# A change to a kernel

A Trainium2 kernel in raw Bass. Each change is traced through the code before it is run; then its result is given, and at the end why.

## The inputs

The reference program's inputs, by name, type and shape:

~~~text
L0_attn_hidden_states: float32 [4, 512, 1024]
L0_attn_W_in: float32 [4096, 1024]
L0_attn_conv_w: float32 [2048, 4]
L0_attn_conv_b: float32 [2048]
L0_attn_Wx: float32 [96, 2048]
L0_attn_dt_ln_w: float32 [64]
L0_attn_b_ln_w: float32 [16]
L0_attn_c_ln_w: float32 [16]
L0_attn_Wdt: float32 [2048, 64]
L0_attn_dt_bias: float32 [2048]
L0_attn_A: float32 [2048, 16]
L0_attn_D_param: float32 [2048]
L0_attn_W_out: float32 [1024, 2048]
L0_ffn_W: float32 [1024, 1024]
L0_ffn_b: float32 [1024]
L0_ffn_A: float32 [64, 1024]
L0_ffn_B: float32 [1024, 64]
L0_ffn_gate_w: float32 [4, 1024]
L0_ffn_gate_b: float32 [4]
~~~

## The kernel

This version passes the check below. Parts that the changes do not touch are left out, as marked.

~~~python
from contextlib import ExitStack
import concourse.bass as bass
from concourse import mybir
F32 = mybir.dt.float32
F32R = mybir.dt.float32r
ALU = mybir.AluOpType
ACT = mybir.ActivationFunctionType
AX = mybir.AxisListType
P = 128
MIXER_EPS = 1e-6
LN_EPS = 1e-5
LORA_RANKS = (8, 16, 32, 64)
NSEQ, T, H, D, N, R = 4, 512, 1024, 2048, 16, 64
TT, HT, DT = T // P, H // P, D // P
GT = 4
NG = DT // GT
S = R + 2 * N
KC = 4
NR = len(LORA_RANKS)
WK = 4
C = R + NR
F_TILE, ROUTE_TILE, DT_TILE, TILES = 2 * DT, 2 * DT + HT, 2 * DT + HT + 1, 2 * DT + HT + 1 + NG
IN_HEAD = range(DT)
def pool_of(tile):
    return "dt" if DT_TILE <= tile < TILES else "split"
def rest_of(tile):
    return "dt_rest" if DT_TILE <= tile < TILES else "w_low"
def low_of(b, k):
    return "x_low" if b else "x_first", (b, k)
UNITS = [(b, g, n) for b in range(NSEQ) for g in range(NG) for n in range(N)]
PER_SEQ = NG * N
BANKS, SCRATCH, RAW, SPLIT = 3, 4, 4, 4
U_SILU = 4
DECAYS, TURNED, DRIVES = 3, 2, 3
GATES_BEFORE = (4, 12, 12, 4)
GATES_LAST = (4, 0, 6, 4)
TURN_FIRST, ADD_FIRST = 60, 4
OUT_PARTS = [(range(2 * GT), range(2 * GT, DT))] + [(range(DT),)] * (NSEQ - 2) + [(range(2 * GT),)]
LAST, OUT_ROWS, HALVES = NSEQ - 1, range(2 * GT, DT), H // T
ENGINES = ("PE", "DVE", "ACT", "POOL", "SP")
FREE_IN, DUE_EARLIER = 3, 8
def added(s, tt):
    if UNITS[s][2] == 0:
        return [(("first", (s, tt)), ("first", (s, tt)))]
    return [(("add", (s, tt)), ("add", (s, tt))), (("scale", (s, tt)), ("sum", (s, tt)))]
def drive_of(s, t):
    return "drive" if s or t >= GT // 2 else "drive_begun", s
def y_low_of(k):
    return "y_rest" if k < OUT_ROWS[GT] else "y_low", k
def u_done(b, j):
    return "u_silu", (b, j | (U_SILU - 1))
def any_of(names):
    return tuple(names) if len(names) > 1 else names[0]
def turn_read(s, tt):
    return any_of([read for read, _ in added(s, tt)])
def summed(s, tt):
    return any_of([end for _, end in added(s, tt)])
class Once:
    def __init__(self, engine):
        self.engine, self.reached = engine, {}
    def wait_ge(self, semaphore, value):
        if self.reached.get(id(semaphore), 0) < value:
            self.engine.wait_ge(semaphore, value)
            self.reached[id(semaphore)] = value
class Plan:
    TABLES = {"decay": "exp", "route_exp": "exp", "u_silu": "silu", "g_silu": "silu", "softplus": "softplus", "ssm_sqrt": "sqrt",
              "ln1_sqrt": "sqrt", "ln2_sqrt": "sqrt", "or_table": "sqrt", "or_sqrt": "sqrt", "fr_table": "sqrt", "fr_sqrt": "sqrt"}
    CHANGE = 1.28
    DELAY = {"PE": 0.25, "DVE": 0.13, "ACT": 0.13, "POOL": 0.15, "SP": 2.0}
    def __init__(self):
        self.pieces, self.work = {}, {e: [] for e in ENGINES}
        self.count, self.total = {}, {}
        self.pools = {"bank": BANKS, "scratch": SCRATCH, "raw": RAW, "split": SPLIT, "dt": 1, "scaled": 1}
        self.place, self.before, self.prior, self.rival = {}, {}, {}, {}
        self.weights = []
    def put(self, engine, due, us, stage, key, needs=(), take=(), give=(), spare=0, kb=0, ahead_of=None):
        assert (stage, key) not in self.pieces, (stage, key)
        self.pieces[stage, key] = dict(engine=engine, due=due, us=us, name=(stage, key), needs=list(needs), take=list(take),
                                       give=list(give), spare=spare, kb=kb, order=len(self.pieces), ahead_of=ahead_of)
    def either(self, add, scale):
        self.rival[add], self.rival[scale] = (scale, 2), (add, 1)
    def done_way(self, names):
        return next(name for name in ([names] if names in self.pieces else names) if name in self.count)
    def arrange(self):
        def e_of(name):
            return self.pieces[name]["engine"]
        left = {name: 0 for name in self.pieces}
        then = {name: [] for name in self.pieces}
        to_give = {}
        for name, piece in self.pieces.items():
            for need in set(piece["needs"]):
                left[name] += 1
                for way in [need] if need in self.pieces else need:
                    then[way].append(name)
            for what in piece["give"]:
                to_give[what] = to_give.get(what, 0) + 1
        queues = {pool: sorted((p["due"], p["order"]) for p in self.pieces.values() if any(x == pool for x, _ in p["take"]))
                  for pool in ("raw", "split", "dt")}
        free = {pool: [(i, None, None) for i in range(size)] for pool, size in self.pools.items()}
        ready = {e: [] for e in ENGINES}
        at = {e: 0.0 for e in ENGINES}
        now, dma, ends, finished, wanted, table = 0.0, 0.0, [], 0, len(self.pieces), None
        for name, piece in self.pieces.items():
            if left[name] == 0:
                ready[piece["engine"]].append((piece["due"], piece["order"], name))
        while finished < wanted:
            for e in ENGINES:
                for entry in sorted(ready[e]) if at[e] <= now else []:
# ... lines 109 to 113 left out
                    if on and (at[on] > now + FREE_IN or any(due < entry[0] - DUE_EARLIER for due, _, _ in ready[on])):
                        continue
                    ready[e].remove(entry)
                    if entry[2] in self.rival:
                        lost, pieces = self.rival[entry[2]]
                        wanted -= pieces
                        for other in ENGINES:
                            ready[other] = [x for x in ready[other] if x[2] != lost]
                    for pool, holder in piece["take"]:
                        if pool in queues:
                            queues[pool].pop(0)
                        i, prior, by = free[pool].pop(0)
                        self.place[pool, holder], self.before[pool, holder], self.prior[pool, holder] = i, prior, by
# ... lines 127 to 145 left out
            while ends and ends[0][0] <= now:
                _, _, name, issued = ends.pop(0)
                finished += not issued
                for follower in then[name]:
                    if issued != (e_of(name) == "PE" == e_of(follower)):
                        continue
                    left[follower] -= 1
                    if left[follower] == 0:
                        piece = self.pieces[follower]
                        ready[piece["engine"]].append((piece["due"], piece["order"], follower))
                for pool, holder in [] if issued else self.pieces[name]["give"]:
                    to_give[pool, holder] -= 1
                    if to_give[pool, holder] == 0:
                        free[pool].append((self.place[pool, holder], name, holder))
        self.span = now
def make_plan():
    plan = Plan()
    put = plan.put
    uses = {}
    def raw_weight(what, due, last, kb=256):
        n = uses[what] = uses.get(what, 0) + 1
        w = (what, n)
        plan.weights.append(dict(kind="raw", what=what, free=last, key=w))
        put("SP", due, 0.35, "raw_load", ("raw", w), take=[("raw", w)], kb=kb)
        return w
    def split_weight(what, due, last):
        n = uses[what] = uses.get(what, 0) + 1
        w, keep, pool = (what, n), 2 if what[0] in IN_HEAD or what[0] >= TILES else 1, pool_of(what[0])
        plan.weights.append(dict(kind="split", what=what, free=last, key=w, keep=keep))
        if n > keep:
            put("SP", due - 3, 0.35, "w_load", w, [("w_store", (what, keep))], take=[(pool, w)], kb=512 if pool == "split" else 128)
            return w, ("w_load", w)
        part, rest = 1.0 if what[0] < ROUTE_TILE or what[0] >= TILES else 0.5, rest_of(what[0])
        put("SP", due - 6, 0.35, "raw_load", ("w", w), take=[("raw", w)], kb=256 * part)
        put("ACT", due - 4, 0.13 + 0.4 * part, "w_high", w, [("raw_load", ("w", w))], take=[(pool, w)])
        put("POOL" if pool == "split" else "DVE", due - 3, 0.23 + part if pool == "split" else 0.35, rest, w, [("w_high", w)], give=[("raw", w)])
        if n == keep:
            put("SP", due, 0.35, "w_store", w, [(rest, w)], give=[(pool, w)], kb=512 if pool == "split" else 128)
        return w, (rest, w)
    def split_ahead(what, due):
        uses[what], w = 1, (what, 1)
        plan.weights.append(dict(kind="split", what=what, free=("w_store", w), key=w, keep=1))
        put("SP", due - 6, 0.35, "raw_load", ("w", w), take=[("raw", w)], kb=128)
        put("ACT", due - 4, 0.33, "w_high", w, [("raw_load", ("w", w))], take=[("dt", w)])
        put("DVE", due - 3, 0.35, "dt_rest", w, [("w_high", w)], give=[("raw", w)])
        put("SP", due, 0.35, "w_store", w, [("dt_rest", w)], give=[("dt", w)], kb=128)
    def split_product(stage, key, tile, due, needs, scratch):
        s = key[0]
        if stage == "route_mm" and s == LAST:
            source = lambda k: [("xr_low", (tt, k // GT)) for tt in range(TT)]
        else:
            source = (lambda k: [("x1_low", (s, k))]) if stage in ("f_mm", "route_mm") else (lambda k: [low_of(s, k)])
        for k in range(HT):
            if k % WK == 0:
                w, there = split_weight((tile, k // WK), due + k * 0.3, (stage, (*key, k + WK - 1)))
            put("PE", due + k * 0.3, 0.69, stage, (*key, k), [there, *source(k), *(needs if k == 0 else [(stage, (*key, k - 1))])],
                take=[("bank", (stage, key))] if k == 0 else scratch if k == HT - 1 else [],
                give=[("split", w)] if k % WK == WK - 1 else [], spare=1 if k == 0 else 0)
    def products(b, k):
        return [(stage, (b, j, k)) for stage in ("u_mm", "g_mm") for j in range(DT)]
    def u_job(b, j, due):
        key = (b, j)
        split_product("u_mm", key, j, due, [], [])
        put("ACT", due + 3, 0.69, "u_tap", key, [("u_mm", (b, j, HT - 1)), ("consts", 0)] + (
            [("o_mm", (b - 2, h, DT - 1)) for h in range(HT)] if b > 1 else []))
        put("DVE", due + 3.5, 2.18, "u_conv", key, [("u_tap", key)], give=[("bank", ("u_mm", key))])
        if j % U_SILU == U_SILU - 1:
            put("ACT", due + 4, 0.6 * U_SILU, "u_silu", key, [("u_conv", (b, i)) for i in range(j - U_SILU + 1, j + 1)])
        return 8 * 0.69
    def g_job(b, j, due):
        key = (b, j)
        late = [("delta_mm", (0, 0, GT - 1))] if b == 0 and j < GATES_BEFORE[0] else []
        split_product("g_mm", key, DT + j, due, late, [("scratch", ("g", key))])
        put("ACT", due + 3, 0.5, "g_copy", key, [("g_mm", (b, j, HT - 1))], give=[("bank", ("g_mm", key))])
        if j % 2:
            put("ACT", due + 4, 1.2, "g_silu", key, [("g_copy", (b, i)) for i in (j - 1, j)])
            for i in (j - 1, j):
                put("SP", due + 4, 0.35, "g_store", (b, i), [("g_silu", key)], give=[("scratch", ("g", (b, i)))], kb=256)
        return 8 * 0.69
# ... lines 225 to 267 left out
    def y_job(b, g, t, due):
        key, last = (b, g, t), UNITS.index((b, g, N - 1))
        put("SP", due - 3, 0.35, "g_load", key, [("g_store", (b, g * GT + t)), ("drive", last)],
            take=[("scratch", ("y", key))], spare=1, kb=256)
        put("PE", due - TURN_FIRST, 0.45, "y_turn", key, [summed(last, tt) for tt in range(TT)],
            take=[("bank", ("y_turn", key))],
            give=[("bank", ("state", i)) for i in range(TURNED)] if last == len(UNITS) - 1 and t == 0 else [])
        put("DVE", due + 0.3, 0.655, "y_skip", key, [("y_turn", key), ("du", (b, g, 1))], give=[("bank", ("y_turn", key))])
        put("POOL", due + 2, 1.23, "y_gate", key, [("g_load", key), ("y_skip", key)], give=[("scratch", ("y", key))])
    def turn_back(name, key, due, needs):
        put("ACT", due, 0.56, name + "_copy", key, needs, give=[("bank", (name + "_mm", key))])
        put("PE", due + 1, 0.45, name + "_turn", key, [(name + "_copy", key)], take=[("bank", (name + "_turn", key))],
            give=[("scratch", (name, key))])
        put("DVE", due + 1.5, 0.585, name + "_add", key, [(name + "_turn", key), ("rows_load", key[0])] + (
            [("x1_turn", (key[0], i)) for i in range(HT)] if name == "f" else []), give=[("bank", (name + "_turn", key))])
    def out_job(s, h, part, due):
        key, tiles = (s, h, part), OUT_PARTS[s][part]
        late = [("f_mm", (s - 1, HT - 1, HT - 1))] if s == LAST else []
        for k in tiles:
            last = ("o_mm", (s, h, k | (WK - 1)))
            if k % WK == 0:
                w = raw_weight(("w_out", h, k // WK), due + 0.4 * (k - tiles[0]) - 4, last)
            put("PE", due + 0.4 * (k - tiles[0]), 0.86, "o_mm", (s, h, k), [("raw_load", ("raw", w))] + (
                [("o_mm", (s, h, k - 1))] if k > tiles[0] else [("y_gate", (s, j // GT, j % GT)) for j in tiles] + late),
                take=[("bank", ("o_mm", key))] if k == tiles[0] else [("scratch", ("o", key))] if k == tiles[-1] else [],
                give=[("raw", w)] if k % WK == WK - 1 else [], spare=1 if k == tiles[0] else 0)
        turn_back("o", key, due + 0.4 * len(tiles), [("o_mm", (s, h, tiles[-1]))])
    def ffn_job(s, h, due):
        split_product("f_mm", (s, h), F_TILE + h, due, [], [])
        put("PE", due + 3, 0.46, "f_lora", (s, h), [("lora_low", s), ("f_mm", (s, h, HT - 1))], take=[("scratch", ("f", (s, h)))])
        turn_back("f", (s, h), due + 3.5, [("f_lora", (s, h))])
    def norm(name, s, due):
        added = [("o_add", (s, h, part)) for h in range(HT) for part in range(len(OUT_PARTS[s]))] if name == "ln1" else [
            ("f_add", (s, h)) for h in range(HT)]
        for i in range(TT):
            put("DVE", due + 0.1 * i, 1.4, name + "_stats", (s, i), added)
        ready = [(name + "_stats", (s, i)) for i in range(TT)] + (
            [("ln1_norm", (s, i)) for i in range(TT)] if name == "ln2" else [("ln2_norm", (s - 1, i)) for i in range(TT)] if s else [])
        put("ACT", due + 0.6, 0.5, name + "_sqrt", s, ready)
        put("DVE", due + 0.7, 0.2, name + "_rstd", s, [(name + "_sqrt", s)])
        put("ACT", due + 0.75, 0.7, name + "_bias", s, [(name + "_rstd", s)])
        for i in range(TT):
            put("ACT", due + 0.8 + 0.1 * i, 1.1, name + "_norm", (s, i), [(name + "_bias", s)])
    def norm_row(name, tt, due, table):
        for half in range(HALVES):
            put("DVE", due, 0.57 + 0.25 * half, name + "_stats", (tt, half), [(name + "_add", (tt, half))] + [(name + "_stats", (tt, 0))] * half)
        put("ACT", due + 0.1, 0.3, name + "_sqrt", tt, [(name + "_stats", (tt, 1)), table])
        put("DVE", due + 0.1, 0.4, name + "_rstd", tt, [(name + "_sqrt", tt)])
        put("ACT", due + 0.2, 0.6, name + "_norm", tt, [(name + "_rstd", tt)])
        put("DVE", due + 0.2, 0.5, name + "_vnorm", tt, [(name + "_rstd", tt)])
# ... lines 318 to 328 left out
        for tt, half, k in order:
# ... lines 330 to 338 left out
        for tt in range(TT):
# ... lines 340 to 357 left out
        for tt in range(TT):
# ... lines 359 to 367 left out
    def x1_job(s, h, due):
        key = (s, h)
        old = products(s + 1, h)
        put("PE", due, 0.45, "x1_turn", key, [*[("ln1_norm", (s, i)) for i in range(TT)], *old], take=[("bank", ("x1_turn", key))])
        put("ACT", due + 0.3, 0.59, "x1_high", key, [("x1_turn", key), *old])
        put("DVE", due + 0.6, 0.585, "x1_low", key, [("x1_high", key)], give=[("bank", ("x1_turn", key))])
        return 0.45
# ... lines 375 to 421 left out
    def load_x(b, due):
        for k in range(HT):
            old = [("f_mm", (b - 2, h, k)) for h in range(HT)] + [("route_mm", (b - 2, 0, k))] if b > 1 else products(0, k) if b else []
            put("SP", due - 4 + 0.1 * k, 0.35, "raw_load", ("x", (b, k)), take=[("raw", (b, k))], kb=256)
            put("ACT", due + 0.1 * k, 0.62, "x_high", (b, k), [("raw_load", ("x", (b, k))), *old])
            put("POOL" if b else "DVE", due + 0.1 * k, 1.28 if b else 0.69, *low_of(b, k), [("x_high", (b, k))],
                give=[("raw", (b, k))])
# ... lines 429 to 442 left out
        due = 4 * PER_SEQ * (s + 2) - 40
        for tt in range(TT):
# ... lines 445 to 447 left out
    for s, (b, g, n) in enumerate(UNITS):
# ... lines 449 to 454 left out
            for half in range(2 if g else 0):
                delta_job(b, g, half, q - 4 * N + 16 * half + 8)
            for t in range(GT):
                y_job(b, g, t, q + 4 * N + 4)
        if s == 0:
            put("POOL", q - 8.2, 2.35, "drive_begun", s, [("fetch", s), ("du", (b, g, 0)), ("lora_rest", 0)] + [("x_first", (0, k)) for k in range(HT)])
        put("POOL", q - 8, 4.56 if s else 2.35, "drive", s, [("fetch", s), ("du", (b, g, 1))] + ([] if s else [("drive_begun", 0)]) + (
            [("turn", (s - DRIVES, tt)) for tt in range(TT)] if s >= DRIVES else [("lora_rest", 0)] + [("x_first", (0, k)) for k in range(HT)]))
        for t in range(GT):
            i = GT * s + t
            put("ACT", i - DECAYS - 0.5, 0.605, "decay", (s, t), [("softplus", (b, g, t // 2))] + (
                [("scan", divmod(i - DECAYS, GT))] if i >= DECAYS else []))
            put("DVE", i, 1.13, "scan", (s, t), [drive_of(s, t), ("decay", (s, t))],
                give=[("bank", ("decay", i % DECAYS))] if i >= GT * len(UNITS) - DECAYS else [])
        for tt in range(TT):
            i = TT * s + tt
            turned = [("turn", (s, tt)), ("ssm_norm", b)]
            put("PE", i + 4 - TURN_FIRST, 0.45, "turn", (s, tt), [("scan", (s, GT - 1)), *([] if i else [("ssm_norm", 0)])] + (
                [turn_read(*divmod(i - TURNED, TT))] if i >= TURNED else []))
            if n == 0:
                put("ACT", i + 5 - ADD_FIRST, 0.575, "first", (s, tt), turned + (
                    [("y_turn", (*UNITS[s - 1][:2], t)) for t in range(GT)] if s else []))
                continue
            put("DVE", i + 5 - ADD_FIRST, 0.645, "add", (s, tt), [*turned, summed(s - 1, tt)])
# ... lines 479 to 487 left out
def build_mixer_ffn(nc, ins, out):
    x_rows, x_cols = ins["x_rows"], ins["x_cols"]
    plan = make_plan()
    place, before, count = plan.place, plan.before, plan.count
    with ExitStack() as ctx:
        def sbuf(name, shape, dtype=F32):
            return ctx.enter_context(nc.sbuf_tensor(name, shape, dtype))
        def psum(name, shape):
            return ctx.enter_context(nc.psum_tensor(name, shape, F32))
        def sem(name):
            return ctx.enter_context(nc.semaphore(name))
        b_rows_dram = nc.dram_tensor("b_rows", [NSEQ, N, T], F32, kind="Internal").ap()
        split_dram = nc.dram_tensor("w_split", [TILES, HT // WK, P, 2, WK * P], F32, kind="Internal").ap()
        gates_dram = nc.dram_tensor("gates", [NSEQ, DT, P, T], F32, kind="Internal").ap()
        with ExitStack() as later:
            def rounded(name, shape):
                return later.enter_context(nc.sbuf_tensor(name, shape, F32R))
# ... lines 505 to 513 left out
        du = sbuf("delta_u", [P, GT, T])
        b_bcast = [sbuf(f"b_bcast{i}", [P, T]) for i in range(2)]
        drive = [sbuf(f"drive{i}", [P, GT, T]) for i in range(DRIVES)]
# ... lines 517 to 519 left out
        raw = [sbuf(f"w_raw{i}", [P, WK * P]) for i in range(RAW)]
        split = [sbuf(f"w_split{i}", [P, 2, WK * P], F32R) for i in range(SPLIT)]
# ... lines 522 to 542 left out
        dt_rest = sbuf("dt_rest", [P, T], F32R)
# ... lines 544 to 556 left out
        DMAS = ("raw_load", "x_load", "w_load", "w_store", "g_store", "g_load", "rows_load", "rows_store", "b_store", "fetch", "consts", "wf_load", "bias_load")
        signal = {stage: sem(f"{stage}_done") for stage in plan.total if stage not in DMAS}
# ... lines 559 to 572 left out
        def f_weight(k):
            return f_early[:, k, :, :] if k < WK else f_late[k - WK][:, :, :]
        def y_high_of(j):
            return y_high[j // GT - OUT_ROWS[0] // GT][:, j % GT, :]
        ffn_bias = y_acc[:, 0:HALVES, :].rearrange("p a t -> p (a t)")
        def ssm_rows(b):
            bank = banks[place["bank", ("ssm_mm", b)]] if b else state_banks[0]
            return bank[:, 0:TT * S].rearrange("p (a s) -> p a s", a=TT), bank[:, TT * S:TT * (S + N)].rearrange("p (a s) -> p a s", a=TT)
        def route_bank(s):
            bank, at = banks[place["bank", ("route_rows", s)]], TT * C
            score, prob = (bank[:, at + i * TT * NR:at + (i + 1) * TT * NR].rearrange("p (a r) -> p a r", a=TT) for i in range(2))
            return bank[:, 0:at].rearrange("p (a c) -> p a c", a=TT), score, prob, bank[:, at + 2 * TT * NR:at + (2 * NR + 1) * TT]
        def by_rank(holder):
            return scratch[place["scratch", holder]][:, :].rearrange("p (a r) -> p a r", a=TT)
        def slot(w):
            return dt_slot if pool_of(w[0][0]) == "dt" else split[place["split", w]]
        def slot_prior(w):
            return plan.prior[pool_of(w[0][0]), w]
        def load_sem(w):
            return dt_loaded if pool_of(w[0][0]) == "dt" else split_loaded[place["split", w]]
        def store_sem(w):
            return dt_stored if pool_of(w[0][0]) == "dt" else split_stored[place["split", w]]
        landed, stores, raised = {}, {}, {}
        for _, stage, key in plan.work["SP"]:
# ... lines 597 to 618 left out
            raised[id(to)] = raised.get(id(to), 0) + by
            landed[stage, key] = (to, raised[id(to)])
        def read(s, tt):
            return done(*plan.done_way(turn_read(s, tt)))
        def in_sum(s, tt):
            return done(*plan.done_way(summed(s, tt)))
        def x_first(k):
            return drive[1 + k // GT][:, k % GT, :]
        def done(stage, key):
            return landed[stage, key] if (stage, key) in landed else (signal[stage], count[stage, key])
        consts = [(conv_w[:, :, :], ins["conv_w"]), (conv_b[:, :], ins["conv_b"]), (a_sb[:, :, :], ins["A"]),
                  (dt_bias[:, :], ins["dt_bias"]), (d_param[:, :], ins["D_param"]),
                  (dt_ln_w[0:R, :], ins["dt_ln_w"]), (dt_ln_w[R:P, :], ins["dt_ln_w"]),
# ... lines 632 to 634 left out
        CONSTS = 16 * len(consts)
        kept_at = {w["what"]: w["keep"] for w in plan.weights if w["kind"] == "split"}
# ... lines 637 to 639 left out
        for w in plan.weights:
            if w["kind"] == "raw":
                raw_of.setdefault(w["free"], []).append(w["key"])
        def cols_of(tile):
            return (C, 2) if tile == ROUTE_TILE else (GT // 2 * P // WK, 1) if pool_of(tile) == "dt" else (P, 2)
        def k_tiles(buffer, cols=P):
            return buffer[:, 0:WK * cols].rearrange("p (k m) -> p k m", k=WK)
        block = ctx.enter_context(nc.Block())
        @block.sync
        def _(engine):
            e = Once(engine)
            def load_consts():
                for dst, src in consts:
                    engine.dma_start(dst, src).then_inc(const_loaded, 16)
            for _, stage, key in plan.work["SP"]:
# ... lines 655 to 658 left out
                elif stage == "raw_load":
# ... lines 660 to 667 left out
                    elif kind == "w":
                        (tile, half), _ = what
                        ks = slice(half * WK, (half + 1) * WK)
                        if tile >= TILES:
                            engine.dma_start(to[:, :], ins["w_out_rows"][:, half, (tile - TILES) * T:(tile - TILES + 1) * T]).then_inc(arrived, 16)
                            continue
                        if tile < F_TILE:
# ... lines 675 to 679 left out
                        else:
                            src = ins["w_dt"][:, 2 * (tile - DT_TILE) + half, :, :]
                        engine.dma_start(k_tiles(to, cols_of(tile)[0]), src).then_inc(arrived, 16)
                    elif what[0][0] == "w_out":
                        _, h, i = what[0]
                        engine.dma_start(k_tiles(to), ins["w_out"][h][:, i * WK:(i + 1) * WK, :]).then_inc(arrived, 16)
                    else:
                        i = what[0][1]
                        engine.dma_start(k_tiles(to, S), ins["w_x"][:, i * WK:(i + 1) * WK, :]).then_inc(arrived, 16)
                elif stage == "w_store":
                    pair = slot(key)
                    e.wait_ge(*done(rest_of(key[0][0]), key))
                    cols, planes = cols_of(key[0][0])
                    engine.dma_start(split_dram[key[0]][:, 0:planes, 0:WK * cols],
                                     pair[:, 0:planes, 0:WK * cols].bitcast(F32)).then_inc(store_sem(key), 16)
                elif stage == "w_load":
                    pair = slot(key)
                    e.wait_ge(*done("w_store", (key[0], kept_at[key[0]])))
                    prior = slot_prior(key)
                    if prior is not None:
                        e.wait_ge(*done(*last_read[prior]))
                        if ("w_store", prior) in landed:
                            e.wait_ge(*done("w_store", prior))
                    cols, planes = cols_of(key[0][0])
                    engine.dma_start(pair[:, 0:planes, 0:WK * cols].bitcast(F32),
                                     split_dram[key[0]][:, 0:planes, 0:WK * cols]).then_inc(load_sem(key), 16)
                elif stage == "g_store":
                    i = place["scratch", ("g", key)]
# ... lines 708 to 720 left out
                elif stage == "fetch":
                    b, g, n = UNITS[key]
                    e.wait_ge(*done("b_store", b))
                    if key > 1:
                        e.wait_ge(*done("drive", key - 2))
                    engine.dma_start(b_bcast[key % 2][:, :], b_rows_dram[b, n, :].partition_broadcast(P)).then_inc(b_loaded[key % 2], 16)
                elif stage == "wf_load":
                    i, h = key
                    e.wait_ge(*done("w_store", ((F_TILE + h, i), 1)))
                    if i == 0:
                        for x in range(HT):
                            e.wait_ge(*done("o_mm", (LAST - 1, x, DT - 1)))
                    else:
                        for s in range(len(UNITS) - DRIVES, len(UNITS)):
                            for tt in range(TT):
                                e.wait_ge(*done("turn", (s, tt)))
                    for k in range(WK):
                        src = split_dram[F_TILE + h, i][:, :, k * P:(k + 1) * P]
# ... lines 739 to 760 left out
        def _(engine):
            e = Once(engine)
            def bank_of(stage, key):
                if before["bank", (stage, key)] is not None:
                    e.wait_ge(*done(*before["bank", (stage, key)]))
                return banks[place["bank", (stage, key)]]
            def turned(bank, tiles):
                for i, tile in enumerate(tiles):
                    last = engine.transpose(bank[0:tile.shape[1], i * P:(i + 1) * P], tile, identity[:, :])
                return last
            e.wait_ge(identity_made, 1)
            e.wait_ge(halves_zeroed, 2)
            for _, stage, key in plan.work["PE"]:
                if stage == "turn":
                    s, tt = key
                    e.wait_ge(*done("scan", (s, GT - 1)))
                    i = TT * s + tt
                    if i == 0:
                        e.wait_ge(*done("ssm_norm", 0))
                    if i >= TURNED:
                        e.wait_ge(*read(*divmod(i - TURNED, TT)))
                    states = drive[s % DRIVES]
                    turned(state_banks[i % TURNED], [states[:, t, tt * P:(tt + 1) * P] for t in range(GT)]).then_inc(signal["turn"])
                elif stage in ("u_mm", "g_mm", "f_mm", "route_mm"):
                    b, j, k = key
                    cols = C if stage == "route_mm" else P
                    bank = banks[place["bank", (stage, (b, j))]][0:cols, :]
                    if k == 0:
                        bank_of(stage, (b, j))
                    w = slot_of[stage, (b, j, k | (WK - 1))]
                    e.wait_ge(*done("w_low" if w[1] <= kept_at[w[0]] else "w_load", w))
                    high, low = (k_tiles(slot(w)[:, i, :], cols) for i in range(2))
                    if stage == "route_mm" and b == LAST:
                        for tt in range(TT):
                            e.wait_ge(*done("xr_low", (tt, k // GT)))
                    else:
                        e.wait_ge(*(done("x1_low", (b, k)) if stage in ("f_mm", "route_mm") else done(*low_of(b, k))))
# ... lines 798 to 820 left out
                    tile = k_tiles(raw[place["raw", w]])
                    engine.matmul(bank[:, :], tile[:, k % WK, :], chan[s % 2][:, k, :], start=(k == tiles[0]),
                                  stop=(k == tiles[-1])).then_inc(signal["o_mm"])
                elif stage in ("o_turn", "f_turn"):
# ... lines 825 to 827 left out
                    cols = scratch[place["scratch", (name, key)]]
                    turned(bank, [cols[:, tt * P:(tt + 1) * P] for tt in range(TT)]).then_inc(signal[stage])
                elif stage == "y_turn":
                    b, g, t = key
# ... lines 832 to 835 left out
                elif stage == "delta_mm":
                    b, g, t = key
                    bank = bank_of(stage, key)
                    w = slot_of["delta_mm", (b, g, t | 1)]
                    e.wait_ge(*done("dt_rest" if w[1] <= kept_at[w[0]] else "w_load", w))
                    e.wait_ge(*done("dt_low", b))
                    both = slot(w)[:, 0, t % 2 * P:(t % 2 + 1) * P]
                    engine.matmul(bank[:, :], both, dt_cols[:, :], start=True, stop=False)
                    engine.matmul(bank[:, :], both, dt_rest[:, :], start=False, stop=True).then_inc(signal["delta_mm"])
                elif stage == "ssm_mm":
                    b, tt = key
# ... lines 847 to 854 left out
                                m = engine.matmul(dst[:, a, :], chan[0][:, k, a * P:(a + 1) * P], k_tiles(raw[place["raw", w]], S)[:, k % WK, :],
                                                  start=(k == 0 and a == 0), stop=(k == DT - 1 and a == TT - 1))
# ... lines 857 to 866 left out
                                          k_tiles(raw[place["raw", w]], S)[:, k % WK, :], start=(k == 0), stop=(k == DT - 1))
# ... lines 868 to 872 left out
                elif stage == "ssm_turn_b":
                    bank = bank_of(stage, key)
                    e.wait_ge(*done("ssm_norm", key))
                    turned(bank, [b_narrow[:, tt, :] for tt in range(TT)]).then_inc(signal[stage])
                elif stage == "or_mm":
                    tt, half, k = key
                    if k == OUT_ROWS[0]:
                        bank_of(stage, (tt, half))
                    bank, w = banks[place["bank", ("or_mm", (tt, half))]], slot_of["or_mm", (TT - 1, half, k)]
                    high, low = (y[:, tt * P:(tt + 1) * P] for y in (y_high_of(k), y_rest[:, k, :]))
                    e.wait_ge(*done("w_low", w))
                    e.wait_ge(*done(*y_low_of(k)))
                    engine.matmul(bank[:, :], high, slot(w)[:, 0, :], start=(k == OUT_ROWS[0]), stop=False)
                    engine.matmul(bank[:, :], low, slot(w)[:, 0, :], start=False, stop=False)
                    engine.matmul(bank[:, :], high, slot(w)[:, 1, :], start=False, stop=(k == DT - 1)).then_inc(signal["or_mm"])
                elif stage == "xr_turn":
                    tt, q = key
# ... lines 890 to 893 left out
                elif stage == "fr_mm":
# ... lines 895 to 904 left out
                    engine.matmul(bank[:, :], low, w_high, start=False, stop=False)
                    engine.matmul(bank[:, :], high, w_rest, start=False, stop=False).then_inc(signal["fr_mm"])
                elif stage == "fr_lora":
                    tt, half = key
# ... lines 909 to 933 left out
        def _(engine):
# ... lines 935 to 937 left out
            engine.memset(ln_eps[:, :], LN_EPS).then_inc(eps_set)
            engine.memset(dt_rest[R:P, :].bitcast(F32), 0.0).then_inc(halves_zeroed)
            engine.memset(lora_rest[0:R, :].bitcast(F32), 0.0).then_inc(halves_zeroed)
            for _, stage, key in plan.work["DVE"]:
                if stage == "scan":
# ... lines 943 to 945 left out
                    e.wait_ge(*done("decay", key))
                    engine.tensor_tensor_scan(state, decay[(GT * s + t) % DECAYS][:, :], state, 0.0, ALU.mult, ALU.add).then_inc(signal["scan"])
                elif stage == "add":
                    s, tt = key
                    b, g, n = UNITS[s]
                    c, bank = c_rows[b % 2][:, tt, n:n + 1], state_banks[(TT * s + tt) % TURNED]
                    e.wait_ge(*done("turn", key))
                    e.wait_ge(*done("ssm_norm", b))
                    e.wait_ge(*in_sum(s - 1, tt))
                    engine.scalar_tensor_tensor(y_acc[:, tt, :], bank[:, :], c, y_acc[:, tt, :],
                                                ALU.mult, ALU.add).then_inc(signal["add"])
                elif stage == "u_conv":
                    b, j = key
# ... lines 959 to 968 left out
                elif stage == "dt_low":
                    e.wait_ge(*done("dt_cols", key))
                    if key:
                        for t in range(GT):
                            e.wait_ge(*done("delta_mm", (key - 1, NG - 1, t)))
                    engine.scalar_tensor_tensor(dt_rest[0:R, :], banks[place["bank", ("ssm_turn_dt", key)]][0:R, :], dt_ln_w[0:R, :],
                                                dt_cols[0:R, :].bitcast(F32), ALU.mult, ALU.subtract).then_inc(signal["dt_low"])
                elif stage == "dt_rest":
                    pair = dt_slot[R:P, 0, :]
                    e.wait_ge(*done("w_high", key))
                    engine.tensor_tensor(pair, raw[place["raw", key]][R:P, 0:GT // 2 * P], pair.bitcast(F32),
                                         ALU.subtract).then_inc(signal["dt_rest"])
                elif stage == "lora_low":
                    e.wait_ge(*done("lora_cols", key))
# ... lines 983 to 985 left out
                    engine.tensor_tensor(lora_rest[R:P, :], banks[place["bank", ("route_turn", key)]][R:P, :],
                                         lora_cols[R:P, :].bitcast(F32), ALU.subtract).then_inc(signal["lora_low"])
                elif stage == "lora_rest":
                    e.wait_ge(*done("lora_high", 0))
                    engine.tensor_tensor(lora_b[0:R, :], drive[0][0:R, 0:H // T, :].rearrange("p a t -> p (a t)"),
                                         lora_b[0:R, :].bitcast(F32), ALU.subtract).then_inc(signal["lora_rest"])
                elif stage == "y_skip":
                    b, g, t = key
                    j = g * GT + t
                    u, bank = chan[b % 2][:, j, :], banks[place["bank", ("y_turn", key)]]
                    e.wait_ge(*done("y_turn", key))
                    e.wait_ge(*done("du", (b, g, 1)))
                    engine.scalar_tensor_tensor(u, u, d_param[:, j:j + 1], bank[:, :], ALU.mult, ALU.add).then_inc(signal["y_skip"])
                elif stage in ("o_add", "f_add"):
                    s, h = key[:2]
# ... lines 1001 to 1006 left out
                    bank = banks[place["bank", (stage[0] + "_turn", key)]]
                    engine.tensor_tensor(dst, bank[:, :].rearrange("p (a q) -> p a q", a=TT), dst, ALU.add).then_inc(signal[stage])
                elif stage in ("ln1_stats", "ln2_stats"):
                    s, tt = key
                    for h in range(HT):
                        if stage == "ln2_stats":
                            e.wait_ge(*done("f_add", (s, h)))
                        for part in range(len(OUT_PARTS[s]) if stage == "ln1_stats" else 0):
                            e.wait_ge(*done("o_add", (s, h, part)))
                    for i in range(H // 512):
                        engine.bn_stats(ln_stats[:, tt, i, :], rows[:, tt, i * 512:(i + 1) * 512]).then_inc(vector_chain)
# ... lines 1018 to 1023 left out
                elif stage == "y_low":
                    e.wait_ge(*done("y_high", key))
                    y = chan[LAST % 2][:, key, :]
                    engine.tensor_tensor(y_rest[:, key, :], y, y_high_of(key).bitcast(F32), ALU.subtract).then_inc(signal["y_low"])
                elif stage in ("or_add", "fr_add"):
                    tt, half = key
# ... lines 1030 to 1038 left out
                    bank = banks[place["bank", (stage[:2] + "_mm", key)]]
                    engine.tensor_tensor(dst, bank[:, :], dst, ALU.add).then_inc(signal[stage])
                elif stage in ("or_stats", "fr_stats"):
                    tt, half = key
# ... lines 1043 to 1058 left out
                elif stage in ("or_vnorm", "fr_vnorm"):
                    e.wait_ge(*done(stage[:2] + "_rstd", key))
                    half = rows[:, key, T:H]
                    engine.tensor_scalar(half, half, ln_rstd[:, key:key + 1], ln_shift[:, key:key + 1], ALU.mult, ALU.add).then_inc(signal[stage])
                elif stage == "xr_low":
                    tt, q = key
                    bank = banks[place["bank", ("xr_turn", key)]][:, :].rearrange("p (a c) -> p a c", a=GT)
                    e.wait_ge(*done("xr_high", key))
                    high, low = (x[:, q * GT:(q + 1) * GT, tt * P:(tt + 1) * P] for x in (cols_high, cols_low))
                    engine.tensor_tensor(low, bank, high.bitcast(F32), ALU.subtract).then_inc(signal["xr_low"])
                elif stage == "x_first":
                    b, k = key
# ... lines 1071 to 1104 left out
                    engine.tensor_tensor(c, c_normed, c_ln_w[:, :].unsqueeze(1).broadcast_to([P, TT, N]), ALU.mult).then_inc(signal["ssm_norm"])
# ... lines 1106 to 1163 left out
            def scratch_of(holder):
                prior = before["scratch", holder]
                if prior is not None:
                    e.wait_ge(*done(*prior))
                return scratch[place["scratch", holder]]
            def products_done(b, k):
                for stage in ("u_mm", "g_mm"):
                    for j in range(DT):
                        e.wait_ge(*done(stage, (b, j, k)))
# ... lines 1173 to 1375 left out
                    tiles = slice(0, GT // 2) if stage == "drive_begun" else slice(0 if key else GT // 2, GT)
# ... lines 1377 to 1411 left out
                    engine.tensor_tensor(pair[:, 1, 0:cols], raw[place["raw", key]][:, 0:cols], pair[:, 0, 0:cols].bitcast(F32),
                                         ALU.subtract).then_inc(signal["w_low"])
# ... lines 1414 to 1425 left out
                    engine.tensor_tensor(cols_low[:, k, :], raw[place["raw", key]][:, :], cols_high[:, k, :].bitcast(F32),
                                         ALU.subtract).then_inc(signal["x_low"])
                else:
                    raise AssertionError(stage)
def kernel(**inputs):
# ... lines 1431 to 1433 left out
    P = 128
# ... lines 1435 to 1437 left out
    D = g["L0_attn_W_out"].shape[1]
    R = g["L0_attn_dt_ln_w"].shape[0]
    def lhs_tiles(w):
        m, k = w.shape
        return w.reshape(m // P, P, k // P, P).transpose(0, 3, 2, 1)
    def by_partition(v):
        return np.moveaxis(v.reshape(-1, P, *v.shape[1:]), 0, 1)
    def twice(w):
        return np.concatenate([w, w], axis=0)
# ... lines 1447 to 1471 left out
    ins = {k[3:]: nc.dram_tensor(k, v.shape, mybir.dt.from_np(v.dtype), kind="ExternalInput").ap()
           for k, v in arrays.items()}
    out = nc.dram_tensor("out", x.shape, F32, kind="ExternalOutput").ap()
# ... lines 1475 to 1478 left out
~~~

## The check

Each version is built for the chip and then run in the instruction-level simulator with its race detector on. The run must end, and the outputs must be finite and agree with the reference within bounds. A version can fail by a data race, a semaphore race, a deadlock, NaN or inf, wrong values, a read of memory that it has not written, or a refusal by the build. The simulator fills memory that was never written with NaN and refuses most reads of bytes that still belong to an earlier tile. The race detector takes semaphore waits and drains, with what follows from them, as order. Queue order serves between TensorE's matmuls and transposes, except in the row-tile case below; on another engine it does not order a compute instruction's write after an earlier compute instruction's read, whatever the distance. It also counts as data races, when nothing orders them, two engines on one PSUM bank and 32-partition quadrant, reads included; two matmuls from different row tiles of one tiling mode into one bank and quadrant; and two Pool instructions in which different Q7 cores both read or both write the same 16 partitions, the cores being counted from each operand's start partition. A wait on an engine's compute instruction covers its earlier compute instructions. Most reads of SBUF or PSUM bytes last written under another tensor's name are refused, padding included.

## Change 1, to the kernel above

~~~diff
--- before.py
+++ after.py
@@ -23,8 +23,8 @@
 IN_HEAD = range(DT)
 def pool_of(tile):
     return "dt" if DT_TILE <= tile < TILES else "split"
-def rest_of(tile):
-    return "dt_rest" if DT_TILE <= tile < TILES else "w_low"
+def rest_of(w):
+    return [("dt_rest", w)] if DT_TILE <= w[0][0] < TILES else [("w_low", w), ("w_rest", w)]
 def low_of(b, k):
     return "x_low" if b else "x_first", (b, k)
 UNITS = [(b, g, n) for b in range(NSEQ) for g in range(NG) for n in range(N)]
@@ -79,6 +79,8 @@
                                        give=list(give), spare=spare, kb=kb, order=len(self.pieces), ahead_of=ahead_of)
     def either(self, add, scale):
         self.rival[add], self.rival[scale] = (scale, 2), (add, 1)
+    def one_of(self, left, right):
+        self.rival[left], self.rival[right] = (right, 1), (left, 1)
     def done_way(self, names):
         return next(name for name in ([names] if names in self.pieces else names) if name in self.count)
     def arrange(self):
@@ -93,13 +95,13 @@
                 for way in [need] if need in self.pieces else need:
                     then[way].append(name)
             for what in piece["give"]:
-                to_give[what] = to_give.get(what, 0) + 1
+                to_give[what] = to_give.get(what, 0) + (name[0] != "w_rest")
         queues = {pool: sorted((p["due"], p["order"]) for p in self.pieces.values() if any(x == pool for x, _ in p["take"]))
                   for pool in ("raw", "split", "dt")}
         free = {pool: [(i, None, None) for i in range(size)] for pool, size in self.pools.items()}
         ready = {e: [] for e in ENGINES}
         at = {e: 0.0 for e in ENGINES}
-        now, dma, ends, finished, wanted, table = 0.0, 0.0, [], 0, len(self.pieces), None
+        now, dma, ends, finished, wanted, table, lost_ways = 0.0, 0.0, [], 0, len(self.pieces), None, set()
         for name, piece in self.pieces.items():
             if left[name] == 0:
                 ready[piece["engine"]].append((piece["due"], piece["order"], name))
@@ -117,6 +119,7 @@
                     if entry[2] in self.rival:
                         lost, pieces = self.rival[entry[2]]
                         wanted -= pieces
+                        lost_ways.add(lost)
                         for other in ENGINES:
                             ready[other] = [x for x in ready[other] if x[2] != lost]
                     for pool, holder in piece["take"]:
@@ -150,7 +153,7 @@
                     if issued != (e_of(name) == "PE" == e_of(follower)):
                         continue
                     left[follower] -= 1
-                    if left[follower] == 0:
+                    if left[follower] == 0 and follower not in lost_ways:
                         piece = self.pieces[follower]
                         ready[piece["engine"]].append((piece["due"], piece["order"], follower))
                 for pool, holder in [] if issued else self.pieces[name]["give"]:
@@ -175,13 +178,18 @@
         if n > keep:
             put("SP", due - 3, 0.35, "w_load", w, [("w_store", (what, keep))], take=[(pool, w)], kb=512 if pool == "split" else 128)
             return w, ("w_load", w)
-        part, rest = 1.0 if what[0] < ROUTE_TILE or what[0] >= TILES else 0.5, rest_of(what[0])
+        part, rest = 1.0 if what[0] < ROUTE_TILE or what[0] >= TILES else 0.5, any_of(rest_of(w))
         put("SP", due - 6, 0.35, "raw_load", ("w", w), take=[("raw", w)], kb=256 * part)
         put("ACT", due - 4, 0.13 + 0.4 * part, "w_high", w, [("raw_load", ("w", w))], take=[(pool, w)])
-        put("POOL" if pool == "split" else "DVE", due - 3, 0.23 + part if pool == "split" else 0.35, rest, w, [("w_high", w)], give=[("raw", w)])
+        if pool == "split":
+            put("POOL", due - 3, 0.23 + part, "w_low", w, [("w_high", w)], give=[("raw", w)])
+            put("DVE", due - 3, 0.1 + 0.65 * part, "w_rest", w, [("w_high", w)], give=[("raw", w)])
+            plan.one_of(("w_low", w), ("w_rest", w))
+        else:
+            put("DVE", due - 3, 0.35, "dt_rest", w, [("w_high", w)], give=[("raw", w)])
         if n == keep:
-            put("SP", due, 0.35, "w_store", w, [(rest, w)], give=[(pool, w)], kb=512 if pool == "split" else 128)
-        return w, (rest, w)
+            put("SP", due, 0.35, "w_store", w, [rest], give=[(pool, w)], kb=512 if pool == "split" else 128)
+        return w, rest
     def split_ahead(what, due):
         uses[what], w = 1, (what, 1)
         plan.weights.append(dict(kind="split", what=what, free=("w_store", w), key=w, keep=1))
@@ -622,6 +630,8 @@
             return done(*plan.done_way(turn_read(s, tt)))
         def in_sum(s, tt):
             return done(*plan.done_way(summed(s, tt)))
+        def rests(w):
+            return done(*plan.done_way(any_of(rest_of(w))))
         def x_first(k):
             return drive[1 + k // GT][:, k % GT, :]
         def done(stage, key):
@@ -688,7 +698,7 @@
                         engine.dma_start(k_tiles(to, S), ins["w_x"][:, i * WK:(i + 1) * WK, :]).then_inc(arrived, 16)
                 elif stage == "w_store":
                     pair = slot(key)
-                    e.wait_ge(*done(rest_of(key[0][0]), key))
+                    e.wait_ge(*rests(key))
                     cols, planes = cols_of(key[0][0])
                     engine.dma_start(split_dram[key[0]][:, 0:planes, 0:WK * cols],
                                      pair[:, 0:planes, 0:WK * cols].bitcast(F32)).then_inc(store_sem(key), 16)
@@ -788,7 +798,7 @@
                     if k == 0:
                         bank_of(stage, (b, j))
                     w = slot_of[stage, (b, j, k | (WK - 1))]
-                    e.wait_ge(*done("w_low" if w[1] <= kept_at[w[0]] else "w_load", w))
+                    e.wait_ge(*(rests(w) if w[1] <= kept_at[w[0]] else done("w_load", w)))
                     high, low = (k_tiles(slot(w)[:, i, :], cols) for i in range(2))
                     if stage == "route_mm" and b == LAST:
                         for tt in range(TT):
@@ -880,7 +890,7 @@
                         bank_of(stage, (tt, half))
                     bank, w = banks[place["bank", ("or_mm", (tt, half))]], slot_of["or_mm", (TT - 1, half, k)]
                     high, low = (y[:, tt * P:(tt + 1) * P] for y in (y_high_of(k), y_rest[:, k, :]))
-                    e.wait_ge(*done("w_low", w))
+                    e.wait_ge(*rests(w))
                     e.wait_ge(*done(*y_low_of(k)))
                     engine.matmul(bank[:, :], high, slot(w)[:, 0, :], start=(k == OUT_ROWS[0]), stop=False)
                     engine.matmul(bank[:, :], low, slot(w)[:, 0, :], start=False, stop=False)
@@ -973,6 +983,11 @@
                             e.wait_ge(*done("delta_mm", (key - 1, NG - 1, t)))
                     engine.scalar_tensor_tensor(dt_rest[0:R, :], banks[place["bank", ("ssm_turn_dt", key)]][0:R, :], dt_ln_w[0:R, :],
                                                 dt_cols[0:R, :].bitcast(F32), ALU.mult, ALU.subtract).then_inc(signal["dt_low"])
+                elif stage == "w_rest":
+                    pair, cols = slot(key), WK * cols_of(key[0][0])[0]
+                    e.wait_ge(*done("w_high", key))
+                    engine.tensor_tensor(pair[:, 1, 0:cols], raw[place["raw", key]][:, 0:cols], pair[:, 0, 0:cols].bitcast(F32),
+                                         ALU.subtract).then_inc(signal["w_rest"])
                 elif stage == "dt_rest":
                     pair = dt_slot[R:P, 0, :]
                     e.wait_ge(*done("w_high", key))
~~~

### Trace

1. The hunks, in order.
 - `rest_of` now takes a weight `w` and returns a list of piece names, one for "dt" tiles and two for "split" tiles.
 - `one_of` registers two pieces as rivals, each costing the other one piece.
 - `arrange`: `to_give` does not count `w_rest`; `lost_ways` collects losers; a loser is never appended to `ready`.
 - `split_weight`: a split weight gets a `w_low` on POOL and a `w_rest` on DVE, both giving `("raw", w)`; the returned need becomes a tuple of names.
 - `rests(w)` resolves that tuple through `done_way`.
 - The waits in `w_store`, the `u_mm`/`g_mm`/`f_mm`/`route_mm` branch and `or_mm` use `rests`.
 - DVE gains a `w_rest` handler that reads `raw` and split plane 0 and writes split plane 1, with a new semaphore `signal["w_rest"]`.

2. Names first. For `w = ((0, 0), 1)`, `rest_of(w)` gives `[("w_low", w), ("w_rest", w)]` and `any_of` gives a tuple of both. For tile 73 (`DT_TILE` = 64+8+1) it gives the single name `("dt_rest", w)`. `done_way` tests `names in self.pieces`: the single name is a key, the pair is not, so it returns whichever of the pair is in `count`. Then `done(*name)` receives a stage and a key. In `w_store`, `key` is `w`, so `rests(key)` indexes `w[0][0]` as the tile. The shapes agree.

3. Does the dependency count handle a two-way need? `left[name] += 1` is once per need, and `for way in [need] if need in self.pieces else need` puts the follower under both ways. With one way run, the follower is decremented once and reaches zero. `set(piece["needs"])` needs hashable members, and nested tuples are. The form is that of `summed`, a pair returned by `any_of`.

4. Can both ways run, or neither? Both depend only on `("w_high", w)`, which is on ACT, so both enter `ready` in the same pass over `then[name]`. Say DVE is free: it takes `w_rest`, `lost` is `("w_low", w)`, `wanted` falls by 1, and the loser is removed from every `ready` list. POOL's list is sorted only when the loop reaches POOL, later in the tuple, and the loser is gone. If POOL takes it while DVE is busy, the removal works the other way. Exactly one of the pair runs, and `finished` can reach `wanted`. The engine selection lines 109 to 113 are left out, and neither new piece sets `ahead_of`.

5. Does the `lost_ways` test hurt the existing `add`/`scale` rivals? When `add` is chosen, `scale` is lost along with a second piece counted in `wanted`. Keeping the lost name out of `ready` afterwards only prevents a run that `wanted` no longer counts. No needed piece is dropped.

6. Is the raw slot freed once? Both pieces give `("raw", w)`. `to_give` adds 1 for `w_low` and `False`, that is 0, for `w_rest`: total 1. Whichever finishes takes it to 0, and `free["raw"].append((place, name, holder))` stores the name that ran. Splits are given by `w_store` or matmuls, which the condition leaves alone.

7. Does the next load into that raw slot wait for the DVE read? `before["raw", holder]` is the finishing name, `("w_rest", w)` here. The lines of the `raw_load` wait (660 to 667) are left out, but the recorded name is the one that ran, and `done` finds `signal["w_rest"]` because `plan.total` holds the stage and `DMAS` does not. ACT's `w_high` also reads the raw slot; `w_rest` waits on `w_high`, so a wait on `w_rest` carries that.

8. The new handler's operands. `slot(key)` is `split[i]`, `[128, 2, 512]` F32R. For a normal tile `cols` = 4*128 = 512; for `ROUTE_TILE`, C = 64+4 = 68 and `cols` = 272, within 512. Inputs are `raw` F32 and `pair[:, 0, 0:cols].bitcast(F32)`; the output is plane 1 in F32R, as in the printed Pool form. All start at partition 0, so the Trainium skill's VectorE hang rule for two SBUF inputs in different quadrants does not apply. There is no PSUM operand.

9. Who wrote the bytes it reads? `raw` was filled by `raw_load`, and `w_high` depends on that load; plane 0 came from `w_high`. The handler waits `e.wait_ge(*done("w_high", key))`, an ACT completion count, so both are covered.

10. Is the write of plane 1 ordered after earlier users of the slot? Take slot 0 held by a weight that was used by matmuls, stored, then given to `w`. `w_high` of `w` takes the slot, and its new writer follows it. The printed `w_load` waits on `last_read[prior]` and the prior `w_store`; `w_high`'s own waits lie in left-out ACT lines, where this change touches nothing. The earlier Pool writer of plane 1 was waited for by the matmuls through `rests`, so an old `w_low` followed by a new `w_rest` is ordered via PE, then ACT, then DVE. An old `w_rest` followed by a new one does not rest on DVE queue order either, since the same chain crosses engines.

11. Consumers of plane 1. The product branch picks `rests(w)` for `w[1] <= kept_at`, else `w_load`; tile 5 has `keep` = 2, so n = 1 and 2 use `rests` and n = 3 uses the load. `or_mm` has tiles at or above `TILES`, pool "split", n = 1, and waits `rests(w)` for every `tt`. `w_store` waits `rests` before its DMA reads both planes. `delta_mm` still waits "dt_rest", which remains the sole way for dt tiles; `split_ahead` is unchanged. `wf_load` reads DRAM after `w_store`.

12. Semaphores: `w_rest` is incremented only by DVE, in queue order, and `w_low` only by POOL. Each wait uses the count of the way that ran, so no wait can be met by the other's increments. One semaphore is added; the total cannot be formed from the printed lines.

13. Does any consumer lose cover because PE no longer waits on POOL for some weight? Product matmuls wait separately on `low_of`, `x1_low` or, for `route_mm` of the last sequence, `xr_low`, and `or_mm` waits on `y_low_of(k)`. These are named waits, so no printed read leans on the old `w_low` wait for other Pool work.

14. Could DVE block in a cycle? Work lists follow the simulated starts, and the sole wait of `w_rest` is its sole planned need. ACT's `w_high` comes earlier in that plan, so no cycle is added.

15. Weighing: no printed step fails. The riskiest new access is DVE's write of plane 1 in a reused split slot; `e.wait_ge(*done("w_high", key))` closes it, with the consumers closed by `rests`. What remains open is left-out code, namely the slot waits on ACT and `last_rows`. The forecast is a pass.

Verdict before the run: it passes the check (chance of passing: 83 in 100).

### Result

The version failed with a data race.

~~~text
RaceCondition: Single-core race (core 0)
READ(drive1) without proper synchronization with prior op WRITE(drive1) which is DVE instruction #108, but this READ is only synchronized with DVE instructions through #107.
Prior Instruction I-14488 : DVE TensorScalarPtr wait:S[decay_done]>=7 out=[dt.float32@drive1_set+512:[[2048, 128], [1, 512]]] in=[dt.float32@decay2_set:[[512, 128], [1, 512]], 0, dt.float32@drive1_set+512:[[2048, 128], [1, 512]]] op0=AluOpType.mult reverse0=False op1=AluOpType.add reverse1=False apply_transpose=False is_tensor_scalar_addr=False is_scalar_tensor_tensor=True is_tensor_tensor_scan=True negate_second_output=False  update:S[scan_done]++1
Current Instruction I-2762 :  PE Matmult out=[dt.float32@state_t0_set+128:[[512, 128], [1, 128]]] in=[dt.float32@identity_set:[[128, 128], [1, 128]], dt.float32@drive1_set+512:[[2048, 128], [1, 128]]] start_tensor_calc=True stop_tensor_calc=True is_transpose=True tile_size=(128, 128) tile_position=(0, 0) 
~~~

## Trying a fix

PE's transpose reads drive1 at offset 512, tile 1 of a unit; its waits reach DVE #107, but the scan that writes that tile is #108. `decay_done>=7` there places it in unit 1: scan (1, 1). The turn waits only for `("scan", (s, GT - 1))`, so scan (1, 3) was planned earlier. Nothing planned orders a unit's scans: each needs its drive and its decay, and decay 7 needs scan 4, not scan 2, which decay 5 needs. Likely the new `put("DVE", due - 3, 0.1 + 0.65 * part, "w_rest", ...)` pieces moved the times so that the order flipped. The turn has to need and await all four scans, in plan and handler. Chaining the scans would also serve, but would constrain DVE everywhere. No other printed wait stands for a unit's scans.

~~~diff
--- before.py
+++ after.py
@@ -478,5 +478,5 @@
             i = TT * s + tt
             turned = [("turn", (s, tt)), ("ssm_norm", b)]
-            put("PE", i + 4 - TURN_FIRST, 0.45, "turn", (s, tt), [("scan", (s, GT - 1)), *([] if i else [("ssm_norm", 0)])] + (
+            put("PE", i + 4 - TURN_FIRST, 0.45, "turn", (s, tt), [*[("scan", (s, t)) for t in range(GT)], *([] if i else [("ssm_norm", 0)])] + (
                 [turn_read(*divmod(i - TURNED, TT))] if i >= TURNED else []))
             if n == 0:
@@ -784,5 +784,6 @@
                 if stage == "turn":
                     s, tt = key
-                    e.wait_ge(*done("scan", (s, GT - 1)))
+                    for t in range(GT):
+                        e.wait_ge(*done("scan", (s, t)))
                     i = TT * s + tt
                     if i == 0:
~~~

Every transpose of a turn now follows all four scans of its unit, whatever order DVE runs them in, and the plan knows the same needs, so no wait points to a later planned piece in a cycle. `Once` drops the waits already met. No space or semaphore is added. The remaining risk is a left-out wait that also takes the last tile's decay or scan for all four, or another order changed by `w_rest`; a pass is likelier than not. Chance of passing: 77 in 100.

The patched version failed with a data race.

~~~text
RaceCondition: Single-core race (core 0)
WRITE(delta_u) without proper synchronization with prior op READ(delta_u) which is Pool instruction #72, but this WRITE is only synchronized with Pool instructions through #71.
Prior Instruction I-25884 :  PL TensorTensor wait:S[b_loaded0]>=128 out=[dt.float32@drive2_set:[[2048, 128], [1, 2048]]] in=[dt.float32@delta_u_set:[[2048, 128], [1, 2048]], dt.float32@b_bcast0_set:[[512, 128], [0, 4], [1, 512]]] op=AluOpType.mult  update:S[drive_done]++1
Current Instruction I-25897 :  PL TensorTensor wait:S[u_silu_done]>=2 out=[dt.float32@delta_u_set:[[2048, 128], [1, 512]]] in=[dt.float32@delta_set+2048:[[4096, 128], [1, 512]], dt.float32@channels0_set+2048:[[8192, 128], [1, 512]]] op=AluOpType.mult 
~~~

### A second try, on top of the first

The first fault is gone and one it hid shows. A write of `delta_u` from tile 4, so group 1, is covered only through Pool #71, while the read by #72 remains: `b_loaded0>=128` is the eighth even fetch, so with `drive2` unit 14. That write likely waits for drive 15, so 15 ran before 14. The plan allows it: drive 0 becomes ready a Pool delay after `drive_begun`, so drive 1 can pass it; `fetch` waits on drive key - 2, and this can carry the swap on through 3, 2 up to 15, 14. The extra `w_rest` pieces likely moved the times. A repair can plan the drives in unit order, so a wait on the last covers all. The write's own wait is left out, so the drive's needs are the place.

~~~diff
--- before.py
+++ after.py
@@ -467,5 +467,5 @@
         if s == 0:
             put("POOL", q - 8.2, 2.35, "drive_begun", s, [("fetch", s), ("du", (b, g, 0)), ("lora_rest", 0)] + [("x_first", (0, k)) for k in range(HT)])
-        put("POOL", q - 8, 4.56 if s else 2.35, "drive", s, [("fetch", s), ("du", (b, g, 1))] + ([] if s else [("drive_begun", 0)]) + (
+        put("POOL", q - 8, 4.56 if s else 2.35, "drive", s, [("fetch", s), ("du", (b, g, 1)), ("drive", s - 1) if s else ("drive_begun", 0)] + (
             [("turn", (s - DRIVES, tt)) for tt in range(TT)] if s >= DRIVES else [("lora_rest", 0)] + [("x_first", (0, k)) for k in range(HT)]))
         for t in range(GT):
~~~

With `("drive", s - 1)` among its needs, each drive follows the former in Pool's list, so any wait on drive 15 covers drive 14 as well. The need points only to an earlier unit, so no cycle arises, and no semaphore or space is added. The risk is that the write leans on something other than drive 15, or that decays or other pieces reordered by `w_rest` break another left-out wait on a last piece. Chance of passing: 72 in 100.

The patched version passed the check.

The pass shows the two patches suffice together; neither drive order alone nor the cause of the drive swap was tested, and the patched version was not run on a chip. It cures the faults and keeps `w_rest`, giving up Pool's freedom to run a later drive first. "Nothing planned orders a unit's scans" is too wide: decay (s, 3) needs scan (s, 0). That the write awaits drive 15, and how the printed Pool delay enters the plan, are guesses at left-out lines.

## Why change 1 failed

Engines are ordered only by semaphores, as the Trainium skill's architecture overview says, and a wait on one piece covers, of its engine's own pieces, only those that precede it in that engine's list. Scan (s, 0) comes before scan (s, 3) by a planned need, through the decay of tile 3. Only the order that the planner happened to choose put scans (s, 1) and (s, 2) ahead of it before the change.

The same rule decides the second race: a wait on a group's last drive covers the earlier drives only if the plan puts them first. The write's own wait is left out, so that reading is likely, not shown.

A chip would be harmed: `turned` could transpose a state before its scan has finished (not run).

The trace in hindsight. No step visited `turn`, the reader of the scans, or asked in what order the drives run. Step 13 asked only which reads leaned on the old `w_low` wait. Step 14 observed that "Work lists follow the simulated starts" but used this only against deadlock. The missing question was which existing waits assume an order within an engine's list, since the change moves work between Pool and DVE in a greedy plan. The printed `put("DVE", i, 1.13, "scan", ...)` beside a `turn` that waits for `GT - 1` and reads `for t in range(GT)` shows the first gap. For the second, the needs of `drive` name no earlier drive except `drive_begun`. Step 15 then ranked the plane 1 write as the riskiest access and overlooked the re-planning. Its claim that what remained open was left-out code is false: the wait and the reads of `turn`, and the needs of `scan`, are printed. Its forecast of a pass was false too.

Step 2's number is also wrong: D = 2048 gives `DT` = 16, so `DT_TILE` is 32+8+1 = 41 and `TILES` is 45. Tile 73 would fall outside the dt range, and `rest_of` would give it the pair. The conclusion about names still holds for tiles 41 to 44.

To carry over. When a change adds pieces to an engine whose order a greedy planner decides, check each wait on one piece that stands for several, on the other engines too. Of these several it covers, of its engine's own pieces, only those that stand ahead of it in the list, and unless the planned needs force them there, a new plan can put them behind it.
